# A change to a kernel

A Trainium2 kernel in Tile for eight cores. Each change is traced through the code before it is run; then its result is given, and at the end why.

## The inputs

From the reference program:

~~~python
kernel_name = 'mk_xattn_ffn_d1_seqx_r8_eff607'
~~~

The reference program's inputs, by name, type and shape, before any split over the cores:

~~~text
x: bfloat16 [64, 64, 128]
ctx_1024: bfloat16 [64, 64, 128]
L0_xattn_Wq: bfloat16 [128, 1024]
L0_xattn_Wk: bfloat16 [128, 1024]
L0_xattn_Wv: bfloat16 [128, 1024]
L0_xattn_Wo: bfloat16 [1024, 128]
L0_ffn_scale: bfloat16 [128]
L0_ffn_centroids: bfloat16 [8, 128]
L0_ffn_up_w: bfloat16 [8, 128, 512]
L0_ffn_down_w: bfloat16 [8, 256, 128]
~~~

## The kernel

This version passes the check below.

~~~python
import random
from contextlib import ExitStack
import concourse.bass as bass
from concourse import mybir
F32 = mybir.dt.float32
BF16 = mybir.dt.bfloat16
F16 = mybir.dt.float16
U32 = mybir.dt.uint32
ALU = mybir.AluOpType
ACT = mybir.ActivationFunctionType
AX = mybir.AxisListType
class Plan:
    SLOTS = 8
    SAME = 0.1
    CROSS = 0.2
    def __init__(self):
        self.ops = {}
    def op(self, key, cost, deps, fn, alloc=(), free=(), t=0, at=0.0, n=0):
        assert key not in self.ops, key
        for d in deps:
            assert d in self.ops, (key, d)
        self.ops[key] = dict(key=key, cost=cost, deps=list(deps), fn=fn, alloc=tuple(alloc), free=tuple(free), t=t, at=at, n=len(self.ops), code=2 * n)
    def order(self, bias, penalty=0.0, noise=0.0, rng=None):
        ops = self.ops
        level = {k: 0.0 for k in ops}
        users = {k: [] for k in ops}
        for k in reversed(list(ops)):
            o = ops[k]
            level[k] += min(o["cost"].values())
            for d in o["deps"]:
                users[d].append(k)
                level[d] = max(level[d], level[k] + 0.2)
        prio = {k: level[k] + bias * (3 - ops[k]["t"]) + (rng.uniform(-noise, noise) if rng else 0.0) for k in ops}
        readers = {}
        for k, o in ops.items():
            for s in o["free"]:
                readers[s] = readers.get(s, 0) + 1
        engine = {}
        done, where, start = {}, {}, {}
        slots = [0.0] * self.SLOTS
        code, block = 100, 0.3
        last_free = {}
        waiting = {k: len(o["deps"]) for k, o in ops.items()}
        ready = [k for k in ops if not waiting[k]]
        while ready:
            cands = []
            for k in ready:
                o = ops[k]
                need = len(o["alloc"])
                if need > len(slots):
                    continue
                slot = sorted(slots)[need - 1] if need else 0.0
                best = None
                for e, c in o["cost"].items():
                    b = max([engine.get(e, 0.0), slot, o["at"]] + [done[d] + (self.SAME if where[d] == e else self.CROSS) for d in o["deps"]])
                    if e == "T" and (code + o["code"]) // 256 > code // 256:
                        b = max(b, block + 3.65)
                    f = b + c + (penalty if e == "D" else 0.0)
                    if best is None or f < best[0]:
                        best = (f, b, e, b + c)
                cands.append((best[1], best[2], best[3], k))
            assert cands, "no slot"
            first = min(cands)
            near = [c for c in cands if c[1] == first[1] and c[0] <= first[0] + 0.08]
            b, e, f, k = max(near, key=lambda c: (prio[c[3]], -ops[c[3]]["n"]))
            o = ops[k]
            ready.remove(k)
            start[k], done[k], where[k], engine[e] = b, f, e, f
            if e == "T":
                if (code + o["code"]) // 256 > code // 256:
                    block = b
                code += o["code"]
            if o["alloc"]:
                slots = sorted(slots)[len(o["alloc"]):]
            for s in o["free"]:
                readers[s] -= 1
                last_free[s] = max(last_free.get(s, 0.0), f + 0.2)
                if not readers[s]:
                    slots.append(last_free[s])
            for u in users[k]:
                waiting[u] -= 1
                if not waiting[u]:
                    ready.append(u)
        assert len(done) == len(ops)
        self.done, self.start, self.where = done, start, where
        return sorted(ops, key=lambda k: (start[k], ops[k]["n"]))
    def search(self, trials):
        rng = random.Random(1)
        best = None
        for i in range(trials):
            args = (rng.uniform(0.5, 4.0), rng.uniform(0.0, 1.0), rng.choice((0.0, 0.5, 1.5)))
            order = self.order(*args, rng=rng)
            end = max(self.done.values())
            if best is None or end < best[0]:
                best = (end, order, dict(self.where))
        return best
    def emit(self, nc):
        eng = {"A": nc.scalar, "D": nc.vector, "P": nc.gpsimd, "T": nc.tensor}
        _, order, where = self.search(200)
        for k in order:
            self.ops[k]["fn"](eng.get(where[k]))
def input_shard_spec():
    b = (("core_a", "core_b", "hbm"), None, None)
    return {"x": b, "ctx_1024": b}
def kernel(tc, ins, outs):
    nc = tc.nc
    x, ctx = ins["x"], ins["ctx_1024"]
    out = outs[0]
    with ExitStack() as es:
        cst = es.enter_context(tc.sbuf_pool(name="cst", bufs=1))
        wk = es.enter_context(tc.sbuf_pool(name="wk", bufs=4))
        psum = es.enter_context(tc.psum_pool(name="psum", bufs=8))
        def bank(shape, dt=F32, name="pb"):
            return psum.tile(shape, dt, tag="b", name=name)
        xs = cst.tile([128, 4, 128], BF16, name="xs")
        cs = cst.tile([128, 4, 128], BF16, name="cs")
        wq = cst.tile([128, 1024], BF16, name="wq")
        wkk = cst.tile([128, 1024], BF16, name="wkk")
        wv = cst.tile([128, 1024], BF16, name="wv")
        wo = cst.tile([128, 8, 128], BF16, name="wo")
        upw = cst.tile([128, 8, 512], BF16, name="upw")
        dnw = cst.tile([128, 2, 8, 128], BF16, name="dnw")
        cen = cst.tile([8, 128], BF16, name="cen")
        scl = cst.tile([128, 1], BF16, name="scl")
        cv = ctx[:, :, :].flatten_outer_dims().rearrange("(t p) d -> p t d", p=128)
        xv = x[:, :, :].flatten_outer_dims().rearrange("(t p) d -> p t d", p=128)
        Wk, Wq = ins["L0_xattn_Wk"], ins["L0_xattn_Wq"]
        nc.sync.dma_start(out=cs[:, 0:2, :], in_=cv[:, 0:2, :])
        nc.scalar.dma_start(out=wkk[:, 0:512], in_=Wk[:, 0:512])
        nc.sync.dma_start(out=xs[:, 0:2, :], in_=xv[:, 0:2, :])
        nc.scalar.dma_start(out=wkk[:, 512:1024], in_=Wk[:, 512:1024])
        nc.sync.dma_start(out=wq[:], in_=Wq[:, :])
        nc.sync.dma_start(out=cs[:, 2:4, :], in_=cv[:, 2:4, :])
        nc.sync.dma_start(out=wv[:], in_=ins["L0_xattn_Wv"][:, :])
        nc.sync.dma_start(out=xs[:, 2:4, :], in_=xv[:, 2:4, :])
        nc.sync.dma_start(out=cen[:], in_=ins["L0_ffn_centroids"][:, :])
        nc.sync.dma_start(out=scl[:], in_=ins["L0_ffn_scale"][:].rearrange("(p o) -> p o", o=1))
        nc.sync.dma_start(out=wo[:], in_=ins["L0_xattn_Wo"][:, :].rearrange("(c p) d -> p c d", p=128))
        nc.sync.dma_start(out=upw[:], in_=ins["L0_ffn_up_w"][:, :, :].rearrange("e d h -> d e h"))
        for e in range(8):
            nc.sync.dma_start(out=dnw[:, :, e, :], in_=ins["L0_ffn_down_w"][e, :, :].rearrange("(c p) d -> p c d", p=128))
        first = nc.sync.partition_id() == 0
        identf = cst.tile([128, 128], F32, name="identf")
        ident = cst.tile([128, 128], BF16, name="ident")
        identh = cst.tile([128, 128], F16, name="identh")
        selb = cst.tile([128, 8, 128], BF16, name="selb")
        sele = cst.tile([64, 4, 128], F16, name="sele")
        halfid = cst.tile([128, 2, 64], BF16, name="halfid")
        idswap = cst.tile([128, 2, 64], F16, name="idswap")
        wks = cst.tile([128, 8, 2, 64], BF16, name="wks")
        wqs = cst.tile([128, 8, 2, 64], BF16, name="wqs")
        iota8 = cst.tile([128, 8], U32, name="iota8")
        onef = cst.tile([128, 128], F32, name="onef")
        warm = cst.tile([128, 512], BF16, name="warm")
        neghalf = cst.tile([128, 4], F32, name="neghalf")
        ones2 = cst.tile([128, 2], F16, name="ones2")
        wv4 = wv[:].rearrange("p (j h d) -> p h j d", j=8, h=2)
        cT = cst.tile([128, 4, 128], BF16, name="cT")
        xT = cst.tile([128, 4, 128], F16, name="xT")
        xn = cst.tile([128, 4, 128], F16, name="xn")
        st = cst.tile([128, 4, 6], F32, name="st")
        mv = cst.tile([128, 4, 2], F32, name="mv")
        ve = cst.tile([128, 4], F32, name="ve")
        rstd = cst.tile([128, 4], F32, name="rstd")
        cc = cst.tile([128, 3, 8], F32, name="cc")
        scf = cst.tile([128, 1], F32, name="scf")
        cb = cst.tile([128, 2, 8], F32, name="cb")
        mine = [cst.tile([128, 128], BF16, name=f"mine{t}") for t in range(4)]
        every = [nc.dram_tensor(f"every{t}", [8, 128, 128], BF16) for t in range(4)]
        ov = out[:, :, :].flatten_outer_dims().rearrange("(r t a b) d -> t a r (b d)", t=4, a=16, b=8)
        es.enter_context(tc.manual_schedule(engines={
            mybir.EngineType.PE, mybir.EngineType.Activation, mybir.EngineType.DVE, mybir.EngineType.Pool}))
        coll = es.enter_context(tc.collective(replica_groups=[list(range(8))], shared_outs=[e[:, :, :] for e in every], sems=4))
        P = Plan()
        ps = {}
        def copy(e, out_, in_):
            if e is nc.scalar:
                nc.scalar.copy(out_, in_)
            else:
                e.tensor_copy(out_, in_)
        halfid_rows = [halfid[:, b2, :] for b2 in range(2)]
        def setup():
            for name, at in (("dcs0", 2.7), ("dwk0", 2.9), ("dxs0", 3.3), ("dwk1", 3.7), ("dwq", 4.4), ("dcs1", 4.8), ("dwv", 5.5), ("dxs1", 6.0), ("dcen", 6.3)):
                P.op(name, {"-": 0}, [], lambda e: None, at=at)
            P.op("dwo", {"-": 0}, [], lambda e: None, at=7.6)
            P.op("dup", {"-": 0}, [], lambda e: None, at=10.8)
            P.op("ddn", {"-": 0}, [], lambda e: None, at=13.7)
            def memsets(e):
                e.memset(onef[:], 1.0)
                e.memset(warm[:], 0.0)
                e.memset(neghalf[:], -0.5)
                e.memset(ones2[:], 0.0)
                e.memset(ones2[0:64, 0:1], 1.0)
                e.memset(ones2[64:128, 1:2], 1.0)
            P.op("ms", {"D": 0.6}, [], memsets)
            P.op("io", {"P": 1.1}, [], lambda e: e.iota(iota8[:], pattern=[[1, 8]], base=0, channel_multiplier=0))
            P.op("idf", {"P": 0.25}, ["ms"], lambda e: e.affine_select(
                out=identf[:], in_=onef[:], pattern=[[-1, 128]], compare_op=ALU.is_equal, fill=0.0, base=0, channel_multiplier=1))
            def idents(e):
                e.tensor_copy(ident[:], identf[:])
                e.tensor_copy(identh[:], identf[:])
            P.op("ids", {"D": 0.28}, ["idf"], idents)
            def idents2(e):
                for b2 in range(2):
                    e.tensor_copy(halfid[:, b2, :], ident[:, b2 * 64 : b2 * 64 + 64])
                    e.tensor_copy(idswap[:, b2, :], ident[:, 64 - b2 * 64 : 128 - b2 * 64])
            P.op("ids2", {"D": 0.35}, ["ids"], idents2, at=4.0)
            def selects(e):
                for hf in range(2):
                    for hh in range(2):
                        c0 = hf * 64 + (hf ^ hh) * 32
                        e.tensor_copy(
                            selb[hf * 64 : hf * 64 + 64, :, hh * 64 : hh * 64 + 64],
                            ident[hf * 64 : hf * 64 + 64, c0 : c0 + 8].unsqueeze(2).to_broadcast([64, 8, 64]))
            def esel(e):
                for eh in range(2):
                    e.tensor_copy(
                        sele[eh * 32 : eh * 32 + 32, :, :],
                        ident[eh * 32 : eh * 32 + 32, eh * 32 : eh * 32 + 4].unsqueeze(2).to_broadcast([32, 4, 128]))
            P.op("sele", {"P": 1.1}, ["ids"], esel, at=12.0)
            P.op("sel", {"P": 2.2}, ["ids"], selects, at=5.5)
            def swap(dst, src, jh):
                def fn(e):
                    v = src[:].rearrange("p (j h d) -> p j h d", j=8, h=2)
                    for hf in range(2):
                        copy(e, dst[:, jh * 4 : jh * 4 + 4, hf, :], v[:, jh * 4 : jh * 4 + 4, 1 - hf, :])
                return fn
            for jh in range(2):
                P.op(f"wks{jh}", {"D": 0.25, "A": 0.62, "P": 0.65}, [f"dwk{jh}"], swap(wks, wkk, jh))
                P.op(f"wqs{jh}", {"D": 0.25, "A": 0.62, "P": 0.65}, ["dwq"], swap(wqs, wq, jh))
            def warmup(e):
                pw = bank([128, 512], F32, "pw")
                for i in range(5):
                    e.matmul(pw[:], lhsT=warm[:, 0:128], rhs=warm[:], start=True, stop=True)
            P.op("warm", {"T": 2.13}, ["ms"], warmup, at=0.9)
            for u in range(2):
                U = slice(2 * u, 2 * u + 2)
                def cT_mm(e, u=u):
                    pc = ps[f"pc{u}"] = bank([128, 2, 128], BF16, "pc")
                    for t in range(2):
                        e.transpose(pc[:, t, :], cs[:, 2 * u + t, :], ident[:])
                P.op(f"pc{u}", {"T": 0.22}, [f"dcs{u}", "ids", "warm"], cT_mm, alloc=[f"pc{u}"], t=2 * u, n=2)
                P.op(f"cT{u}", {"A": 0.27, "D": 0.2}, [f"pc{u}"], lambda e, u=u, U=U: copy(e, cT[:, U, :], ps[f"pc{u}"][:]), free=[f"pc{u}"], t=2 * u)
                def stats(e, u=u, U=U):
                    for t in range(2 * u, 2 * u + 2):
                        e.bn_stats(out=st[:, t, :], in_=xs[:, t, :])
                    for t in range(2 * u, 2 * u + 2):
                        e.bn_aggr(out=mv[:, t, :], in_=st[:, t, :])
                    e.tensor_scalar(out=ve[:, U], in0=mv[:, U, 1], scalar1=1e-5, scalar2=None, op0=ALU.add)
                P.op(f"st{u}", {"D": 0.75}, [f"dxs{u}"], stats, t=2 * u)
                P.op(f"rstd{u}", {"P": 0.7}, [f"st{u}", "ms"], lambda e, U=U: e.tensor_tensor(out=rstd[:, U], in0=ve[:, U], in1=neghalf[:, 0:2], op=ALU.pow), t=2 * u)
                def norm(e, u=u):
                    for t in range(2 * u, 2 * u + 2):
                        e.tensor_scalar(out=xn[:, t, :], in0=xs[:, t, :], scalar1=mv[:, t, 0:1], scalar2=rstd[:, t : t + 1], op0=ALU.subtract, op1=ALU.mult)
                P.op(f"xn{u}", {"D": 0.45}, [f"rstd{u}"], norm, t=2 * u)
                def xT_mm(e, u=u):
                    px = ps[f"px{u}"] = bank([128, 2, 128], F16, "px")
                    for t in range(2):
                        e.transpose(px[:, t, :], xn[:, 2 * u + t, :], identh[:])
                P.op(f"px{u}", {"T": 0.16}, [f"xn{u}", "ids"], xT_mm, alloc=[f"px{u}"], t=2 * u, n=2)
                P.op(f"xT{u}", {"D": 0.2, "A": 0.27}, [f"px{u}"], lambda e, u=u, U=U: copy(e, xT[:, U, :], ps[f"px{u}"][:]), free=[f"px{u}"], t=2 * u)
            def warmup2(e):
                pw = bank([128, 512], F32, "pw")
                e.matmul(pw[:], lhsT=warm[:, 0:128], rhs=warm[:], start=True, stop=True)
            P.op("warm2", {"T": 0.43}, ["pc0"], warmup2)
            def pcen_mm(e):
                pcen = ps["pcen"] = bank([128, 8], BF16, "pcen")
                e.transpose(pcen[:], cen[:], ident[0:8, 0:8])
            P.op("pcen", {"T": 0.1}, ["dcen", "ids"], pcen_mm, alloc=["pcen"], t=0)
            def cc_v(e):
                e.tensor_copy(scf[:], scl[:])
                e.tensor_copy(cc[:, 2, :], ps["pcen"][:])
                e.tensor_tensor(out=cc[:, 1, :], in0=cc[:, 2, :], in1=cc[:, 2, :], op=ALU.mult)
                e.tensor_scalar(out=cc[:, 0, :], in0=cc[:, 2, :], scalar1=scf[:, 0:1], scalar2=2.0, op0=ALU.mult, op1=ALU.mult)
            P.op("cc", {"D": 0.35}, ["pcen"], cc_v, free=["pcen"], t=0)
            def pcs_mm(e):
                pcs = ps["pcs"] = bank([128, 2, 8], F32, "pcs")
                e.matmul(pcs[:], lhsT=onef[:], rhs=cc[:, 0:2, :], start=True, stop=True)
            P.op("pcs", {"T": 0.15}, ["cc"], pcs_mm, alloc=["pcs"], t=0)
            P.op("cb", {"D": 0.08}, ["pcs"], lambda e: e.tensor_copy(cb[:], ps["pcs"][:]), free=["pcs"], t=0)
        def proj(u):
            for nm_, dst, w, ws, src, dep in (("pk", KTs, wkk, wks, cT, [f"cT{u}"]), ("pq", QTs, wq, wqs, xT, [f"xT{u}"])):
                for jq in range(4):
                    key = f"{nm_}{jq}.{u}"
                    def mm(e, jq=jq, key=key, w=w, ws=ws, src=src):
                        p = ps[key] = bank([128, 2, 2, 2, 64], F32, key[:3])
                        for b2 in range(2):
                            for j in range(2):
                                c = (jq * 2 + j) * 128
                                lhs = ws[:, jq * 2 + j, :, :].rearrange("p h d -> p (h d)") if b2 else w[:, c : c + 128]
                                e.matmul(p[:, j, b2, :, :], lhsT=lhs, rhs=src[:, 2 * u : 2 * u + 2, b2 * 64 : b2 * 64 + 64], start=True, stop=True)
                    P.op(key, {"T": 0.25}, dep + [f"w{nm_[1]}s{jq // 2}", "warm2"], mm, alloc=[key], t=2 * u, n=4)
                    P.op("e" + key, {"A": 0.48, "D": 0.6}, [key],
                         lambda e, jq=jq, key=key, dst=dst: copy(e, dst[u][:, jq * 2 : jq * 2 + 2, :, :, :], ps[key][:]), free=[key], t=2 * u)
        KTs = [cst.tile([128, 8, 2, 2, 64], F16, name=f"KT{u}") for u in range(2)]
        QTs = [cst.tile([128, 8, 2, 2, 64], F16, name=f"QT{u}") for u in range(2)]
        def prog(t):
            T = {}
            def tile(name, shape, dt):
                T[name] = wk.tile(shape, dt, name=name)
            for name, shape, dt in (
                ("V", [128, 2, 512], F16), ("nm", [128, 2, 32], BF16),
                ("nmT", [128, 64], BF16), ("PT", [128, 8, 2, 64], F16), ("r", [128, 8, 2], F32), ("on", [128, 8, 2, 64], F16),
                ("ot", [128, 8, 128], F16), ("x2", [128, 128], F32), ("s6", [128, 6], F32), ("m2", [128, 2], F32),
                ("v2", [128, 2], F32), ("rs", [128, 2], F32), ("x2T", [128, 128], F32), ("nmean", [128, 1], F32),
                ("s1", [128, 8], F32), ("sc", [128, 8], F32), ("mx8", [128, 8], F32), ("ix8", [128, 8], U32),
                ("maskp", [128, 2, 32], F16), ("xf", [128, 128], F16), ("mT", [64, 128], F16), ("mb", [128, 8, 128], F16), ("xfT", [128, 128], F16), ("z", [128, 128], F32),
                ("base", [128, 128], F32), ("mxT", [128, 8, 128], F16), ("th", [128, 2, 128], F32), ("u", [128, 2, 128], F32),
                ("h", [128, 2, 128], F16), ("hm", [128, 2, 8, 128], F16),
            ):
                tile(name, shape, dt)
            KT, QT = KTs[t // 2][:, :, :, t % 2, :], QTs[t // 2][:, :, :, t % 2, :]
            V, nm, nmT, PT, r, on, ot, x2 = (T[n] for n in "V nm nmT PT r on ot x2".split())
            s6, m2, v2, rs, x2T, nmean, s1, sc, mx8, ix8 = (T[n] for n in "s6 m2 v2 rs x2T nmean s1 sc mx8 ix8".split())
            maskp, xf, mT, mb, xfT, z, base, mxT, th, u, h, hm = (T[n] for n in "maskp xf mT mb xfT z base mxT th u h hm".split())
            def zero(e):
                e.memset(nm[:], 0.0)
                e.memset(maskp[:], 0.0)
            P.op(f"nm0s.{t}", {"P": 0.2}, [], zero, t=t)
            def op(key, cost, deps, fn, alloc=(), free=(), n=1):
                dd = [d[1:] if d[0] == "!" else f"{d}.{t}" for d in deps]
                P.op(f"{key}.{t}", cost, dd, fn, [f"{a}.{t}" for a in alloc], [f"{a}.{t}" for a in free], t=t, n=n)
            def mk(name, shape, dt=F32):
                b = ps[f"{name}.{t}"] = bank(shape, dt, name)
                return b
            def get(name):
                return ps[f"{name}.{t}"]
            for b2 in range(2):
                def pv_mm(e, b2=b2):
                    p = mk(f"pv{b2}", [128, 512])
                    for hh in range(2):
                        e.matmul(p[hh * 64 : hh * 64 + 64, :], lhsT=cT[:, t, b2 * 64 : b2 * 64 + 64], rhs=wv4[:, hh, :, :], start=True, stop=True)
                op(f"pv{b2}", {"T": 0.3}, [f"!cT{t // 2}", "!dwv"], pv_mm, alloc=[f"pv{b2}"], n=2)
                op(f"epv{b2}", {"A": 0.48, "D": 0.6}, [f"pv{b2}"], lambda e, b2=b2: copy(e, V[:, b2, :], get(f"pv{b2}")[:]), free=[f"pv{b2}"])
            def s_mm(e):
                p = [mk("s0", [128, 8, 64]), mk("s1", [128, 8, 64])]
                for j in range(8):
                    for b2 in range(2):
                        for hf in range(2):
                            e.matmul(
                                p[hf][b2 * 64 : b2 * 64 + 64, j, :],
                                lhsT=QT[hf * 64 : hf * 64 + 64, j, b2, :],
                                rhs=KT[hf * 64 : hf * 64 + 64, j, b2, :],
                                start=True, stop=True,
                            )
            op("s", {"T": 0.33}, [f"!epk{q}.{t // 2}" for q in range(4)] + [f"!epq{q}.{t // 2}" for q in range(4)], s_mm, alloc=["s0", "s1"], n=32)
            for hh in range(2):
                op(f"nm{hh}", {"D": 0.6}, ["s", "nm0s"], lambda e, hh=hh: e.tensor_reduce(
                    out=nm[:, hh, 0:8], in_=get(f"s{hh}")[:], axis=AX.X, op=ALU.max, negate=True), free=[f"s{hh}"])
            def pn_mm(e):
                p = mk("pn", [128, 64])
                for hf in range(2):
                    for b2 in range(2):
                        c = hf * 64 + b2 * 32
                        e.matmul(p[c : c + 32, :], lhsT=nm[:, hf, :], rhs=halfid_rows[b2], start=True, stop=True)
            op("pn", {"T": 0.14}, ["nm0", "nm1", "!ids2"], pn_mm, alloc=["pn"], n=4)
            op("nmT", {"D": 0.13, "A": 0.16}, ["pn"], lambda e: copy(e, nmT[:], get("pn")[:]), free=["pn"])
            def st_mm(e):
                p = [mk("st0", [128, 8, 64]), mk("st1", [128, 8, 64])]
                for j in range(8):
                    for hf in range(2):
                        e.matmul(p[hf][:, j, :], lhsT=selb[hf * 64 : hf * 64 + 64, j, :], rhs=nmT[hf * 64 : hf * 64 + 64, :],
                                 start=(j == 0), stop=False, skip_group_check=True)
                for j in range(8):
                    for hh in range(2):
                        for hf in range(2):
                            e.matmul(
                                p[hf][hh * 64 : hh * 64 + 64, j, :],
                                lhsT=KT[hf * 64 : hf * 64 + 64, j, hf ^ hh, :],
                                rhs=QT[hf * 64 : hf * 64 + 64, j, hf ^ hh, :],
                                start=False, stop=True, skip_group_check=True,
                            )
            op("st", {"T": 0.74}, ["nmT", "!sel"], st_mm, alloc=["st0", "st1"], n=48)
            for jb in range(2):
                op(f"PT{jb}", {"A": 0.48}, ["st"], lambda e, jb=jb: e.activation(
                    out=PT[:, :, jb, :], in_=get(f"st{jb}")[:], func=ACT.Exp, scale=0.125), free=[f"st{jb}"])
            def pd_mm(e):
                p = mk("pd", [128, 8, 2])
                for j in range(8):
                    e.matmul(p[:, j, :], lhsT=PT[:, j, :, :].rearrange("p h q -> p (h q)"), rhs=ones2[:], start=True, stop=True)
            op("pd", {"T": 0.2}, ["PT0", "PT1"], pd_mm, alloc=["pd"], n=8)
            op("r", {"D": 0.17}, ["pd"], lambda e: e.reciprocal(r[:], get("pd")[:]), free=["pd"])
            def o_mm(e):
                p = [mk("o0", [128, 8, 64]), mk("o1", [128, 8, 64])]
                for j in range(8):
                    for b2 in range(2):
                        for hh in range(2):
                            hf = b2 ^ hh
                            e.matmul(
                                p[hh][hf * 64 : hf * 64 + 64, j, :],
                                lhsT=PT[hh * 64 : hh * 64 + 64, j, hf, :],
                                rhs=V[hh * 64 : hh * 64 + 64, b2, j * 64 : j * 64 + 64],
                                start=True, stop=True,
                            )
            op("o", {"T": 0.33}, ["PT0", "PT1", "epv0", "epv1", "pd"], o_mm, alloc=["o0", "o1"], n=32)
            for hh in range(2):
                op(f"on{hh}", {"D": 0.6}, ["o", "r"], lambda e, hh=hh: e.tensor_tensor(
                    out=on[:, :, hh, :], in0=get(f"o{hh}")[:], in1=r[:, :, hh].unsqueeze(2).to_broadcast([128, 8, 64]), op=ALU.mult), free=[f"o{hh}"])
            for jh in range(2):
                def pot_mm(e, jh=jh):
                    p = mk(f"pot{jh}", [128, 4, 128], F16)
                    for j in range(4):
                        e.transpose(p[0:64, j, :], on[:, jh * 4 + j, 0, :], identh[:])
                        e.transpose(p[64:128, j, :], on[:, jh * 4 + j, 1, :], idswap[:].rearrange("p h d -> p (h d)"))
                op(f"pot{jh}", {"T": 0.28}, ["on0", "on1", "!ids2"], pot_mm, alloc=[f"pot{jh}"], n=8)
                op(f"ot{jh}", {"D": 0.33, "A": 0.48}, [f"pot{jh}"], lambda e, jh=jh: copy(e, ot[:, jh * 4 : jh * 4 + 4, :], get(f"pot{jh}")[:]), free=[f"pot{jh}"])
            def py_mm(e):
                p = mk("py", [128, 128])
                for j in range(8):
                    e.matmul(p[:], lhsT=ot[:, j, :], rhs=wo[:, j, :], start=(j == 0), stop=(j == 7))
            op("py", {"T": 0.53}, ["ot0", "ot1", "!dwo"], py_mm, alloc=["py"], n=8)
            def x2_v(e):
                e.tensor_tensor(out=x2[:], in0=get("py")[:], in1=xs[:, t, :], op=ALU.add)
            op("x2", {"D": 0.2}, ["py"], x2_v, free=["py"])
            op("bns", {"D": 0.2}, ["x2"], lambda e: e.bn_stats(out=s6[:], in_=x2[:]))
            op("bna", {"D": 0.07}, ["bns"], lambda e: e.bn_aggr(out=m2[:], in_=s6[:]))
            def v2_v(e):
                e.tensor_scalar(out=v2[:, 0:1], in0=m2[:, 1:2], scalar1=1.0 + 1e-6, scalar2=1e-11, op0=ALU.mult, op1=ALU.add)
                e.tensor_scalar(out=v2[:, 1:2], in0=m2[:, 1:2], scalar1=1e-5, scalar2=None, op0=ALU.add)
            op("stat2", {"D": 0.14}, ["bna"], v2_v)
            op("rs", {"P": 0.66}, ["stat2"], lambda e: e.tensor_tensor(out=rs[:], in0=v2[:], in1=neghalf[:, 0:2], op=ALU.pow))
            op("pxt", {"T": 0.2}, ["x2"], lambda e: e.transpose(mk("pxt", [128, 128])[:], x2[:], identf[:]), alloc=["pxt"])
            op("x2T", {"A": 0.16, "D": 0.2}, ["pxt"], lambda e: copy(e, x2T[:], get("pxt")[:]), free=["pxt"])
            op("psr", {"T": 0.14}, ["x2T", "!cc"], lambda e: e.matmul(mk("psr", [128, 8])[:], lhsT=x2T[:], rhs=cc[:, 0, :], start=True, stop=True), alloc=["psr"])
            def nmean_v(e):
                e.tensor_scalar(out=nmean[:], in0=m2[:, 0:1], scalar1=-1.0, scalar2=None, op0=ALU.mult)
            op("nmean", {"D": 0.07}, ["bna"], nmean_v)
            op("s1", {"D": 0.14}, ["psr", "nmean", "!cb"], lambda e: e.scalar_tensor_tensor(
                out=s1[:], in0=cb[:, 0, :], scalar=nmean[:], in1=get("psr")[:], op0=ALU.mult, op1=ALU.add), free=["psr"])
            op("sc", {"D": 0.14}, ["s1", "rs"], lambda e: e.scalar_tensor_tensor(
                out=sc[:], in0=s1[:], scalar=rs[:, 0:1], in1=cb[:, 1, :], op0=ALU.mult, op1=ALU.subtract))
            op("mx8", {"D": 0.08}, ["sc"], lambda e: e.max(out=mx8[:], in_=sc[:]))
            op("ix8", {"D": 0.08}, ["mx8"], lambda e: e.max_index(out=ix8[:], in_max=mx8[:], in_values=sc[:]))
            op("route", {"D": 0.08}, ["ix8", "!io", "nm0s"], lambda e: e.tensor_tensor(
                out=maskp[:, :, 0:4], in0=iota8[:].rearrange("p (a b) -> p a b", a=2), in1=ix8[:, 0:1].unsqueeze(2).to_broadcast([128, 2, 4]), op=ALU.is_equal))
            op("xf", {"D": 0.26}, ["rs"], lambda e: e.tensor_scalar(
                out=xf[:], in0=x2[:], scalar1=m2[:, 0:1], scalar2=rs[:, 0:1], op0=ALU.subtract, op1=ALU.mult))
            op("mt", {"T": 0.1}, ["route", "!ids"], lambda e: e.transpose(mk("mt", [64, 128], F16)[:], maskp[:].rearrange("p a b -> p (a b)"), identh[:]), alloc=["mt"])
            op("mT", {"D": 0.13, "A": 0.16}, ["mt"], lambda e: copy(e, mT[:], get("mt")[:]), free=["mt"])
            def mb_mm(e):
                p = [mk("mb0", [128, 4, 128]), mk("mb1", [128, 4, 128])]
                for i in range(4):
                    for eh in range(2):
                        e.matmul(p[eh][:, i, :], lhsT=sele[eh * 32 : eh * 32 + 32, i, :], rhs=mT[eh * 32 : eh * 32 + 32, :], start=True, stop=True)
            op("mbm", {"T": 0.35}, ["mT", "!sele"], mb_mm, alloc=["mb0", "mb1"], n=8)
            op("xft", {"T": 0.1}, ["xf", "!ids"], lambda e: e.transpose(mk("xft", [128, 128], F16)[:], xf[:], identh[:]), alloc=["xft"])
            def xfT_v(e):
                if e is nc.scalar:
                    e.mul(xfT[:], get("xft")[:], scf[:, 0:1])
                else:
                    e.tensor_scalar(out=xfT[:], in0=get("xft")[:], scalar1=scf[:, 0:1], scalar2=None, op0=ALU.mult)
            op("xfT", {"D": 0.16, "A": 0.25}, ["xft", "!cc"], xfT_v, free=["xft"])
            for eh in range(2):
                E4 = slice(eh * 4, eh * 4 + 4)
                op(f"mb{eh}", {"A": 0.48, "D": 0.6}, ["mbm"], lambda e, eh=eh, E4=E4: copy(e, mb[:, E4, :], get(f"mb{eh}")[:]), free=[f"mb{eh}"])
                op(f"mxT{eh}", {"D": 0.33, "P": 1.2}, [f"mb{eh}", "xfT"], lambda e, E4=E4: e.tensor_tensor(
                    out=mxT[:, E4, :], in0=mb[:, E4, :], in1=xfT[:].unsqueeze(1).to_broadcast([128, 4, 128]), op=ALU.mult))
            for g, nm_ in ((1, "pg"), (0, "pa")):
                def pu_mm(e, g=g, nm_=nm_):
                    p = mk(nm_, [128, 2, 128])
                    for c in range(2):
                        cw = (2 * g + c) * 128
                        for i in range(8):
                            e.matmul(p[:, c, :], lhsT=upw[:, i, cw : cw + 128], rhs=mxT[:, i, :], start=(i == 0), stop=(i == 7))
                op(nm_, {"T": 1.06}, ["mxT0", "mxT1", "!dup"], pu_mm, alloc=[nm_], n=16)
            op("th", {"A": 0.26}, ["pg"], lambda e: e.activation(out=th[:], in_=get("pg")[:], func=ACT.Tanh, scale=0.5))
            op("u", {"D": 0.34}, ["th"], lambda e: e.scalar_tensor_tensor(
                out=u[:], in0=th[:], scalar=1.0, in1=get("pg")[:], op0=ALU.add, op1=ALU.mult), free=["pg"])
            op("h", {"D": 0.34}, ["u", "pa"], lambda e: e.tensor_tensor(out=h[:], in0=u[:], in1=get("pa")[:], op=ALU.mult), free=["pa"])
            for c in range(2):
                for eh in range(2):
                    E4 = slice(eh * 4, eh * 4 + 4)
                    op(f"hm{c}{eh}", {"D": 0.33, "P": 1.2}, ["h", f"mb{eh}"], lambda e, c=c, E4=E4: e.tensor_tensor(
                        out=hm[:, c, E4, :], in0=mb[:, E4, :], in1=h[:, c, :].unsqueeze(1).to_broadcast([128, 4, 128]), op=ALU.mult))
            for eh in range(2):
                def dn_mm(e, eh=eh):
                    p = mk("pys", [128, 128]) if eh == 0 else get("pys")
                    for c in range(2):
                        for i in range(eh * 4, eh * 4 + 4):
                            e.matmul(p[:], lhsT=hm[:, c, i, :], rhs=dnw[:, c, i, :], start=(eh == 0 and c == 0 and i == 0), stop=(eh == 1 and c == 1 and i == 7))
                op(f"dn{eh}", {"T": 0.53}, [f"hm0{eh}", f"hm1{eh}", "!ddn"] + (["dn0"] if eh else []), dn_mm, alloc=["pys"] if eh == 0 else [], n=8)
            def base_p(e):
                e.tensor_scalar(out=z[:], in0=x2[:], scalar1=m2[:, 0:1], scalar2=rs[:, 1:2], op0=ALU.subtract, op1=ALU.mult)
                e.tensor_tensor(out=base[:], in0=z[:], in1=x2[:], op=ALU.add)
            op("base", {"P": 1.2}, ["rs"], base_p)
            op("mine", {"D": 0.2}, ["dn1", "base"], lambda e: e.scalar_tensor_tensor(
                out=mine[t][:], in0=get("pys")[:], scalar=0.5, in1=base[:], op0=ALU.mult, op1=ALU.add), free=["pys"])
            def send(e):
                inc = coll.remote_dma_broadcast_einops(every[t][:, :, :], mine[t][:], remote_sem=coll.sems[t], repeat="R p f -> S R p f")
                coll.wait_inc(coll.sems[t], inc, acquire=[every[t][:, :, :]])
                nc.sync.dma_start(out=ov[t], in_=every[t][:, :, :].rearrange("r (a b) d -> a r (b d)", a=16), cond=first)
            op("send", {"P": 0.3}, ["mine"], send)
            op("bcast", {"X": 0.73}, ["send"], lambda e: None)
            P.op(f"issue.{t}", {"S%d" % t: 1.1}, [f"bcast.{t}"], lambda e: None, t=t)
            op("out", {"X": 0.79}, ["issue"], lambda e: None)
        setup()
        for u in range(2):
            proj(u)
            prog(2 * u)
            prog(2 * u + 1)
        P.emit(nc)
~~~

## The check

Each version is built for the chip and then run in the instruction-level simulator with its race detector on. The run must end, and the outputs must be finite and agree with the reference within bounds. A version can fail by a data race, a semaphore race, a deadlock, NaN or inf, wrong values, a read of memory that it has not written, or a refusal by the build. The simulator fills memory that was never written with NaN and refuses most reads of bytes that still belong to an earlier tile. Tile gives a tile its slot at its first write; tiles of one tag take their slots in the order in which the code first writes them, while other ready work may be reordered; a deadlock over slots is found when the kernel is built.

## Change 1, to the kernel above

~~~diff
--- before.py
+++ after.py
@@ -143,12 +143,9 @@
         identf = cst.tile([128, 128], F32, name="identf")
         ident = cst.tile([128, 128], BF16, name="ident")
         identh = cst.tile([128, 128], F16, name="identh")
-        selb = cst.tile([128, 8, 128], BF16, name="selb")
         sele = cst.tile([64, 4, 128], F16, name="sele")
-        halfid = cst.tile([128, 2, 64], BF16, name="halfid")
-        idswap = cst.tile([128, 2, 64], F16, name="idswap")
-        wks = cst.tile([128, 8, 2, 64], BF16, name="wks")
-        wqs = cst.tile([128, 8, 2, 64], BF16, name="wqs")
+        halfid = cst.tile([128, 64], BF16, name="halfid")
+        ones = cst.tile([128, 64], BF16, name="ones")
         iota8 = cst.tile([128, 8], U32, name="iota8")
         onef = cst.tile([128, 128], F32, name="onef")
         warm = cst.tile([128, 512], BF16, name="warm")
@@ -178,7 +175,6 @@
                 nc.scalar.copy(out_, in_)
             else:
                 e.tensor_copy(out_, in_)
-        halfid_rows = [halfid[:, b2, :] for b2 in range(2)]
         def setup():
             for name, at in (("dcs0", 2.7), ("dwk0", 2.9), ("dxs0", 3.3), ("dwk1", 3.7), ("dwq", 4.4), ("dcs1", 4.8), ("dwv", 5.5), ("dxs1", 6.0), ("dcen", 6.3)):
                 P.op(name, {"-": 0}, [], lambda e: None, at=at)
@@ -189,6 +185,7 @@
                 e.memset(onef[:], 1.0)
                 e.memset(warm[:], 0.0)
                 e.memset(neghalf[:], -0.5)
+                e.memset(ones[:], 1.0)
                 e.memset(ones2[:], 0.0)
                 e.memset(ones2[0:64, 0:1], 1.0)
                 e.memset(ones2[64:128, 1:2], 1.0)
@@ -202,32 +199,15 @@
             P.op("ids", {"D": 0.28}, ["idf"], idents)
             def idents2(e):
                 for b2 in range(2):
-                    e.tensor_copy(halfid[:, b2, :], ident[:, b2 * 64 : b2 * 64 + 64])
-                    e.tensor_copy(idswap[:, b2, :], ident[:, 64 - b2 * 64 : 128 - b2 * 64])
-            P.op("ids2", {"D": 0.35}, ["ids"], idents2, at=4.0)
-            def selects(e):
-                for hf in range(2):
-                    for hh in range(2):
-                        c0 = hf * 64 + (hf ^ hh) * 32
-                        e.tensor_copy(
-                            selb[hf * 64 : hf * 64 + 64, :, hh * 64 : hh * 64 + 64],
-                            ident[hf * 64 : hf * 64 + 64, c0 : c0 + 8].unsqueeze(2).to_broadcast([64, 8, 64]))
+                    H = slice(b2 * 64, b2 * 64 + 64)
+                    e.tensor_copy(halfid[H, :], ident[H, H])
+            P.op("ids2", {"D": 0.18, "P": 0.5}, ["ids"], idents2, at=4.0)
             def esel(e):
                 for eh in range(2):
                     e.tensor_copy(
                         sele[eh * 32 : eh * 32 + 32, :, :],
                         ident[eh * 32 : eh * 32 + 32, eh * 32 : eh * 32 + 4].unsqueeze(2).to_broadcast([32, 4, 128]))
             P.op("sele", {"P": 1.1}, ["ids"], esel, at=12.0)
-            P.op("sel", {"P": 2.2}, ["ids"], selects, at=5.5)
-            def swap(dst, src, jh):
-                def fn(e):
-                    v = src[:].rearrange("p (j h d) -> p j h d", j=8, h=2)
-                    for hf in range(2):
-                        copy(e, dst[:, jh * 4 : jh * 4 + 4, hf, :], v[:, jh * 4 : jh * 4 + 4, 1 - hf, :])
-                return fn
-            for jh in range(2):
-                P.op(f"wks{jh}", {"D": 0.25, "A": 0.62, "P": 0.65}, [f"dwk{jh}"], swap(wks, wkk, jh))
-                P.op(f"wqs{jh}", {"D": 0.25, "A": 0.62, "P": 0.65}, ["dwq"], swap(wqs, wq, jh))
             def warmup(e):
                 pw = bank([128, 512], F32, "pw")
                 for i in range(5):
@@ -279,28 +259,27 @@
             P.op("pcs", {"T": 0.15}, ["cc"], pcs_mm, alloc=["pcs"], t=0)
             P.op("cb", {"D": 0.08}, ["pcs"], lambda e: e.tensor_copy(cb[:], ps["pcs"][:]), free=["pcs"], t=0)
         def proj(u):
-            for nm_, dst, w, ws, src, dep in (("pk", KTs, wkk, wks, cT, [f"cT{u}"]), ("pq", QTs, wq, wqs, xT, [f"xT{u}"])):
+            for nm_, dst, w, src, dep in (("pk", KTs, wkk, cT, [f"cT{u}"]), ("pq", QTs, wq, xT, [f"xT{u}"])):
                 for jq in range(4):
                     key = f"{nm_}{jq}.{u}"
-                    def mm(e, jq=jq, key=key, w=w, ws=ws, src=src):
-                        p = ps[key] = bank([128, 2, 2, 2, 64], F32, key[:3])
-                        for b2 in range(2):
-                            for j in range(2):
-                                c = (jq * 2 + j) * 128
-                                lhs = ws[:, jq * 2 + j, :, :].rearrange("p h d -> p (h d)") if b2 else w[:, c : c + 128]
-                                e.matmul(p[:, j, b2, :, :], lhsT=lhs, rhs=src[:, 2 * u : 2 * u + 2, b2 * 64 : b2 * 64 + 64], start=True, stop=True)
-                    P.op(key, {"T": 0.25}, dep + [f"w{nm_[1]}s{jq // 2}", "warm2"], mm, alloc=[key], t=2 * u, n=4)
+                    def mm(e, jq=jq, key=key, w=w, src=src):
+                        p = ps[key] = bank([128, 2, 256], F32, key[:3])
+                        for j in range(2):
+                            c = (jq * 2 + j) * 128
+                            e.matmul(p[:, j, :], lhsT=w[:, c : c + 128], rhs=src[:, 2 * u : 2 * u + 2, :], start=True, stop=True)
+                    wdep = f"dwk{jq // 2}" if nm_ == "pk" else "dwq"
+                    P.op(key, {"T": 0.27}, dep + [wdep, "warm2"], mm, alloc=[key], t=2 * u, n=2)
                     P.op("e" + key, {"A": 0.48, "D": 0.6}, [key],
-                         lambda e, jq=jq, key=key, dst=dst: copy(e, dst[u][:, jq * 2 : jq * 2 + 2, :, :, :], ps[key][:]), free=[key], t=2 * u)
-        KTs = [cst.tile([128, 8, 2, 2, 64], F16, name=f"KT{u}") for u in range(2)]
-        QTs = [cst.tile([128, 8, 2, 2, 64], F16, name=f"QT{u}") for u in range(2)]
+                         lambda e, jq=jq, key=key, dst=dst: copy(e, dst[u][:, jq * 2 : jq * 2 + 2, :], ps[key][:]), free=[key], t=2 * u)
+        KTs = [cst.tile([128, 8, 256], F16, name=f"KT{u}") for u in range(2)]
+        QTs = [cst.tile([128, 8, 256], F16, name=f"QT{u}") for u in range(2)]
         def prog(t):
             T = {}
             def tile(name, shape, dt):
                 T[name] = wk.tile(shape, dt, name=name)
             for name, shape, dt in (
-                ("V", [128, 2, 512], F16), ("nm", [128, 2, 32], BF16),
-                ("nmT", [128, 64], BF16), ("PT", [128, 8, 2, 64], F16), ("r", [128, 8, 2], F32), ("on", [128, 8, 2, 64], F16),
+                ("V", [128, 2, 512], F16), ("nm", [128, 2, 8], BF16),
+                ("dg", [128, 2, 8, 64], BF16), ("PT", [128, 8, 2, 64], F16), ("r", [128, 8, 2], F32), ("on", [128, 8, 2, 64], F16),
                 ("ot", [128, 8, 128], F16), ("x2", [128, 128], F32), ("s6", [128, 6], F32), ("m2", [128, 2], F32),
                 ("v2", [128, 2], F32), ("rs", [128, 2], F32), ("x2T", [128, 128], F32), ("nmean", [128, 1], F32),
                 ("s1", [128, 8], F32), ("sc", [128, 8], F32), ("mx8", [128, 8], F32), ("ix8", [128, 8], U32),
@@ -309,14 +288,13 @@
                 ("h", [128, 2, 128], F16), ("hm", [128, 2, 8, 128], F16),
             ):
                 tile(name, shape, dt)
-            KT, QT = KTs[t // 2][:, :, :, t % 2, :], QTs[t // 2][:, :, :, t % 2, :]
-            V, nm, nmT, PT, r, on, ot, x2 = (T[n] for n in "V nm nmT PT r on ot x2".split())
+            KT, QT = (z_[t // 2][:].rearrange("p j (t b q) -> p j t b q", t=2, b=2)[:, :, t % 2, :, :] for z_ in (KTs, QTs))
+            V, nm, dg, PT, r, on, ot, x2 = (T[n] for n in "V nm dg PT r on ot x2".split())
             s6, m2, v2, rs, x2T, nmean, s1, sc, mx8, ix8 = (T[n] for n in "s6 m2 v2 rs x2T nmean s1 sc mx8 ix8".split())
             maskp, xf, mT, mb, xfT, z, base, mxT, th, u, h, hm = (T[n] for n in "maskp xf mT mb xfT z base mxT th u h hm".split())
             def zero(e):
-                e.memset(nm[:], 0.0)
                 e.memset(maskp[:], 0.0)
-            P.op(f"nm0s.{t}", {"P": 0.2}, [], zero, t=t)
+            P.op(f"nm0s.{t}", {"P": 0.1}, [], zero, t=t)
             def op(key, cost, deps, fn, alloc=(), free=(), n=1):
                 dd = [d[1:] if d[0] == "!" else f"{d}.{t}" for d in deps]
                 P.op(f"{key}.{t}", cost, dd, fn, [f"{a}.{t}" for a in alloc], [f"{a}.{t}" for a in free], t=t, n=n)
@@ -329,7 +307,7 @@
                 def pv_mm(e, b2=b2):
                     p = mk(f"pv{b2}", [128, 512])
                     for hh in range(2):
-                        e.matmul(p[hh * 64 : hh * 64 + 64, :], lhsT=cT[:, t, b2 * 64 : b2 * 64 + 64], rhs=wv4[:, hh, :, :], start=True, stop=True)
+                        e.matmul(p[hh * 64 : hh * 64 + 64, :], lhsT=cT[:, t, b2 * 64 : b2 * 64 + 64], rhs=wv4[:, hh ^ b2, :, :], start=True, stop=True)
                 op(f"pv{b2}", {"T": 0.3}, [f"!cT{t // 2}", "!dwv"], pv_mm, alloc=[f"pv{b2}"], n=2)
                 op(f"epv{b2}", {"A": 0.48, "D": 0.6}, [f"pv{b2}"], lambda e, b2=b2: copy(e, V[:, b2, :], get(f"pv{b2}")[:]), free=[f"pv{b2}"])
             def s_mm(e):
@@ -345,32 +323,27 @@
                             )
             op("s", {"T": 0.33}, [f"!epk{q}.{t // 2}" for q in range(4)] + [f"!epq{q}.{t // 2}" for q in range(4)], s_mm, alloc=["s0", "s1"], n=32)
             for hh in range(2):
-                op(f"nm{hh}", {"D": 0.6}, ["s", "nm0s"], lambda e, hh=hh: e.tensor_reduce(
-                    out=nm[:, hh, 0:8], in_=get(f"s{hh}")[:], axis=AX.X, op=ALU.max, negate=True), free=[f"s{hh}"])
-            def pn_mm(e):
-                p = mk("pn", [128, 64])
-                for hf in range(2):
-                    for b2 in range(2):
-                        c = hf * 64 + b2 * 32
-                        e.matmul(p[c : c + 32, :], lhsT=nm[:, hf, :], rhs=halfid_rows[b2], start=True, stop=True)
-            op("pn", {"T": 0.14}, ["nm0", "nm1", "!ids2"], pn_mm, alloc=["pn"], n=4)
-            op("nmT", {"D": 0.13, "A": 0.16}, ["pn"], lambda e: copy(e, nmT[:], get("pn")[:]), free=["pn"])
+                op(f"nm{hh}", {"D": 0.6}, ["s"], lambda e, hh=hh: e.tensor_reduce(
+                    out=nm[:, hh, :], in_=get(f"s{hh}")[:], axis=AX.X, op=ALU.max, negate=True), free=[f"s{hh}"])
+                op(f"dg{hh}", {"D": 0.34, "P": 1.1}, [f"nm{hh}", "!ids2"], lambda e, hh=hh: e.tensor_tensor(
+                    out=dg[:, hh, :, :], in0=halfid[:].unsqueeze(1).to_broadcast([128, 8, 64]), in1=nm[:, hh, :].unsqueeze(2).to_broadcast([128, 8, 64]), op=ALU.mult))
             def st_mm(e):
                 p = [mk("st0", [128, 8, 64]), mk("st1", [128, 8, 64])]
-                for j in range(8):
-                    for hf in range(2):
-                        e.matmul(p[hf][:, j, :], lhsT=selb[hf * 64 : hf * 64 + 64, j, :], rhs=nmT[hf * 64 : hf * 64 + 64, :],
-                                 start=(j == 0), stop=False, skip_group_check=True)
+                for hh in range(2):
+                    for b2 in range(2):
+                        e.matmul(p[b2][hh * 64 : hh * 64 + 64, :, :], lhsT=ones[b2 * 64 : b2 * 64 + 64, :], rhs=dg[b2 * 64 : b2 * 64 + 64, b2 ^ hh, :, :],
+                                 start=True, stop=False, skip_group_check=True)
                 for j in range(8):
                     for hh in range(2):
                         for hf in range(2):
+                            b2 = hf ^ hh
                             e.matmul(
-                                p[hf][hh * 64 : hh * 64 + 64, j, :],
-                                lhsT=KT[hf * 64 : hf * 64 + 64, j, hf ^ hh, :],
-                                rhs=QT[hf * 64 : hf * 64 + 64, j, hf ^ hh, :],
+                                p[b2][hh * 64 : hh * 64 + 64, j, :],
+                                lhsT=KT[hf * 64 : hf * 64 + 64, j, b2, :],
+                                rhs=QT[hf * 64 : hf * 64 + 64, j, b2, :],
                                 start=False, stop=True, skip_group_check=True,
                             )
-            op("st", {"T": 0.74}, ["nmT", "!sel"], st_mm, alloc=["st0", "st1"], n=48)
+            op("st", {"T": 0.6}, ["dg0", "dg1"], st_mm, alloc=["st0", "st1"], n=36)
             for jb in range(2):
                 op(f"PT{jb}", {"A": 0.48}, ["st"], lambda e, jb=jb: e.activation(
                     out=PT[:, :, jb, :], in_=get(f"st{jb}")[:], func=ACT.Exp, scale=0.125), free=[f"st{jb}"])
@@ -379,16 +352,20 @@
                 for j in range(8):
                     e.matmul(p[:, j, :], lhsT=PT[:, j, :, :].rearrange("p h q -> p (h q)"), rhs=ones2[:], start=True, stop=True)
             op("pd", {"T": 0.2}, ["PT0", "PT1"], pd_mm, alloc=["pd"], n=8)
-            op("r", {"D": 0.17}, ["pd"], lambda e: e.reciprocal(r[:], get("pd")[:]), free=["pd"])
+            def r_v(e):
+                p = get("pd")
+                e.reciprocal(r[0:64, :, :], p[0:64, :, :])
+                for hf in range(2):
+                    e.reciprocal(r[64:128, :, hf], p[64:128, :, 1 - hf])
+            op("r", {"D": 0.4}, ["pd"], r_v, free=["pd"])
             def o_mm(e):
                 p = [mk("o0", [128, 8, 64]), mk("o1", [128, 8, 64])]
                 for j in range(8):
                     for b2 in range(2):
                         for hh in range(2):
-                            hf = b2 ^ hh
                             e.matmul(
-                                p[hh][hf * 64 : hf * 64 + 64, j, :],
-                                lhsT=PT[hh * 64 : hh * 64 + 64, j, hf, :],
+                                p[b2 ^ hh][b2 * 64 : b2 * 64 + 64, j, :],
+                                lhsT=PT[hh * 64 : hh * 64 + 64, j, b2, :],
                                 rhs=V[hh * 64 : hh * 64 + 64, b2, j * 64 : j * 64 + 64],
                                 start=True, stop=True,
                             )
@@ -400,9 +377,8 @@
                 def pot_mm(e, jh=jh):
                     p = mk(f"pot{jh}", [128, 4, 128], F16)
                     for j in range(4):
-                        e.transpose(p[0:64, j, :], on[:, jh * 4 + j, 0, :], identh[:])
-                        e.transpose(p[64:128, j, :], on[:, jh * 4 + j, 1, :], idswap[:].rearrange("p h d -> p (h d)"))
-                op(f"pot{jh}", {"T": 0.28}, ["on0", "on1", "!ids2"], pot_mm, alloc=[f"pot{jh}"], n=8)
+                        e.transpose(p[:, j, :], on[:, jh * 4 + j, :, :].rearrange("p h d -> p (h d)"), identh[:])
+                op(f"pot{jh}", {"T": 0.28}, ["on0", "on1"], pot_mm, alloc=[f"pot{jh}"], n=4)
                 op(f"ot{jh}", {"D": 0.33, "A": 0.48}, [f"pot{jh}"], lambda e, jh=jh: copy(e, ot[:, jh * 4 : jh * 4 + 4, :], get(f"pot{jh}")[:]), free=[f"pot{jh}"])
             def py_mm(e):
                 p = mk("py", [128, 128])
~~~

### Trace

1. The diff, in order.
- Constants: `selb`, `idswap`, `wks`, `wqs` go; `halfid` shrinks to [128, 64]; `ones` [128, 64] BF16 is new.
- `setup`: `ones` gets a memset; `idents2` fills the new `halfid`; `selects` and `swap` go.
- `proj`: two matmuls of 256 columns per bank; `KTs`/`QTs` become [128, 8, 256].
- `prog`: `nm` is [128, 2, 8], `dg` replaces `nmT`, and `KT`/`QT` are rearranged views.
- `pv`: the weight half is `hh ^ b2`.
- `nm`/`pn`/`nmT` become `nm`/`dg`; the `pn` bank goes.
- `st_mm`: four seed matmuls over `ones`, then 32 score matmuls into `p[b2]`.
- `r_v`: three reciprocals. `o_mm`: destination `p[b2 ^ hh]` at partitions `b2*64`. `pot`: one full transpose per j.

2. Names and space. Does a dependency still name a removed op? `sel`, `wks*`, `wqs*`, `pn`, `nmT` appear in no remaining list. `nm0s` still exists for `route`, and `ids2` precedes `dg`. Removed constants exceed the added `ones`, while `dg` adds 2048 bytes in four slots and `nm`/`nmT` shrink. Removed `wks` and `wqs` are 2048 bytes each, `selb` 2048. Net growth is small, so no space sum is needed.

3. New constants. `e.memset(ones[:], 1.0)` covers all 128 partitions in `ms`. `ident` depends on `idf`, which depends on `ms`. `e.tensor_copy(halfid[H, :], ident[H, H])`: at b2 = 0 it copies rows 0-63, columns 0-63; at b2 = 1, rows 64-127, columns 64-127. Each is a 64-wide identity, and both halves are written before `dg` reads. VectorE or GpSimd may run it, all in SBUF. Closed.

4. `proj`. At jq = 0 the matmuls take `w[:, 0:128]` and `w[:, 128:256]`; at jq = 3, columns 768 and 896. The output is 256 fp32 columns per j, or 512 for the bank, 2048 bytes: one bank. The rhs is [128, 2, 128] against a flat [128, 256] output. Is that form refused? `pv_mm` already gives a flat 512-column output for an rhs of [128, 8, 64], with equal element counts, and that code builds. The copy writes [128, 2, 256] to the same shape. The view `(t b q)` splits 256 as 2*2*64 and selects t % 2, matching the source order of tile and row. Partition half `hf` now always holds head `hf`.

5. Max and `dg`. In `s_mm`, `p[hf][b2*64...]` receives Q and K of half `hf`, block `b2`. So `nm[b2*64+q, hf, j]` is minus the maximum for head `hf`. `dg[:, hh, :, :]` is [128, 8, 64], halfid broadcast over j times nm broadcast over q, giving a diagonal. The operands are SBUF BF16, legal on VectorE and GpSimd. Each product is nm times 0 or 1, so exact. All of `dg` is written before `st`, which waits on `dg0` and `dg1`.

6. `st_mm` values. The seed at (hh, b2) sums `dg[b2 half, b2 ^ hh]` over q, leaving nm of head `b2 ^ hh` in every row of `p[b2][hh*64...]`. Later, `b2 = hf ^ hh` means hf = b2 ^ hh, so the score written there has the same head. Does `start=True` on the second half clear the first? The PSUM page of the Trainium skill limits the cleared region to the bank times the quadrants written: hh = 0 touches quadrants 0-1 and hh = 1 quadrants 2-3. All 512 columns get bits set, so later matmuls add. The arithmetic closes.

7. `V`, `r`, `o`. PT half `hh`, block b2 holds head `b2 ^ hh`; `pv` uses `wv4[:, hh ^ b2, ...]`, the same head. `pd[b2*64+q, j, hh]` is the denominator of that head. For rows 0-63 head = hh; for rows 64-127 `r[..., hf]` takes column `1 - hf`. `o` goes to bank `b2 ^ hh`, its head. Both halves of `on` thus sit on matching rows, and one transpose with `identh` gives (h d) on 128 partitions, the row order of `wo`. `r` is fully written: rows 0-63 at once, rows 64-127 for hf = 0 and 1. Values close.

8. Which row tile writes which bank? A K = 64 operand starting at partition 0 or 64 selects a row half of the array. Before the change, each bank had one row half: `s` bank hf from half hf, `st` bank hf from half hf, `o` bank hh from half hh. `mbm` likewise keeps eh with eh. `s` still does so.

9. Now `st`, by hand:
- seeds: (hh 0, b2 0) row half 0, bank st0, partitions 0-63; (0, 1) half 1, st1, 0-63; (1, 0) half 0, st0, 64-127; (1, 1) half 1, st1, 64-127.
- j = 0: (hh 0, hf 0) half 0, st0, 0-63; (0, 1) half 1, st1, 0-63; (1, 0) half 0, **st1**, 64-127; (1, 1) half 1, **st0**, 64-127.
- j = 4 and j = 7 repeat this pattern at columns 256 and 448.

The score (1, 0) from row half 0 writes st1, partitions 64-127, where the 512-column seed (1, 1) from row half 1 was issued three matmuls earlier. They share bank and quadrants 2-3. Also, (0, 1) writes st1 from half 1 immediately before (1, 0) writes st1 from half 0.

10. Does anything order them? All are in one `st_mm` on TensorE with no wait between them; only the queue order remains. The TensorE page of the Trainium skill says that matmuls on different row groups overlap, though they start and end in program order. Its PSUM page says that different row tiles may not access one bank at the same time and that software must synchronise them, with a collision measured for one bank and quadrant. Tile's same-bank ordering gives two TensorE instructions queue order only, which is not enough across row tiles. The suspicion stands: st0 and st1 each take unordered writes from both halves.

11. `o_mm` at j = 0: (b2 0, hh 0) half 0, o0, 0-63; (0, 1) half 1, o1, 0-63; (1, 0) half 0, o1, 64-127; (1, 1) half 1, o0, 64-127. Each bank again has both row halves, here in different quadrants. By the stricter wording this is a second conflict; by the per-quadrant measurement it may be harmless.

12. Weighing: names, shapes, written bytes, heads and accumulation bits all close. What remains is that removing the swapped weights broke the one-row-half-per-bank rule. The overlap of step 9 shares bank and quadrant on every schedule and comes first, before `o`. The forecast is a PSUM bank conflict between matmuls of `st_mm`. The doubt is whether the detector checks row tiles; otherwise the values are right.

Verdict before the run: it fails with a data race (chance of passing: 24 in 100).

### Result

The version failed with a data race.

~~~text
concourse.bass_interp.WorkerRaceCondition: Worker process crashed during simulation: 1 (exit code 1), 2 (exit code 1), 3 (exit code 1), 4 (exit code 1), 5 (exit code 1), 6 (exit code 1), 7 (exit code 1), 8 (exit code 1)
Worker 1 raised bass_rust.PsumBankConflict: PSUM bank conflict (core 0): PE WRITE(st1_519) and the earlier PE WRITE(st1_519) both use PSUM bank 5, partitions 64-95, and nothing orders them: the earlier instruction is PE instruction #262 and engine PE is only synchronized with PE instructions through #236. PSUM collision: two Tensor Engine matmuls from different row tiles (stationary operands at SBUF partitions 64 and 0, tiling mode 64x64) write the same PSUM bank quadrant (partitions 64-127 and 64-127) without ordering. The PE array runs different row tiles of one tiling mode concurrently; on  [cut]
Prior Instruction I-523 :  PE Matmult out=[dt.float32@st1_519_set+32768:[[512, 64], [1, 512]]] in=[dt.bfloat16@dg_171_set+65536:[[1024, 64], [1, 512]], dt.bfloat16@ones_140_set+4096:[[64, 64], [1, 64]]] start_tensor_calc=True stop_tensor_calc=False tile_size=(64, 64) tile_position=(64, 64) ldweights=False  layer=timed_kernel
Current Instruction I-526 :  PE Matmult out=[dt.float32@st1_519_set+32768:[[512, 64], [1, 64]]] in=[dt.float16@QT0_167_set+64:[[2048, 64], [1, 64]], dt.float16@KT0_165_set+64:[[2048, 64], [1, 64]]] start_tensor_calc=False stop_tensor_calc=True tile_size=(64, 64) tile_position=(0, 64) ldweights=False  layer=timed_kernel
Prior Instruction Traceback:
File "kernel.py", line 477, in kernel
P.emit(nc)
File "kernel.py", line 101, in emit
self.ops[k]["fn"](eng.get(where[k]))
File "kernel.py", line 334, in st_mm
e.matmul(p[b2][hh * 64 : hh * 64 + 64, :, :], lhsT=ones[b2 * 64 : b2 * 64 + 64, :], rhs=dg[b2 * 64 : b2 * 64 + 64, b2 ^ hh, :, :
~~~

## Trying a fix

Step 9 found it: the message's prior I-523 is the seed (1, 1), tile_position (64, 64); current I-526 is score (1, 0), position (0, 64), both into st1. Seeds follow b2, scores follow hf, so a repair must take seeds out of mode 64x64.

~~~diff
--- before.py
+++ after.py
@@ -146,5 +146,5 @@
         sele = cst.tile([64, 4, 128], F16, name="sele")
         halfid = cst.tile([128, 64], BF16, name="halfid")
-        ones = cst.tile([128, 64], BF16, name="ones")
+        ones = cst.tile([128, 2, 64], BF16, name="ones")
         iota8 = cst.tile([128, 8], U32, name="iota8")
         onef = cst.tile([128, 128], F32, name="onef")
@@ -186,5 +186,7 @@
                 e.memset(warm[:], 0.0)
                 e.memset(neghalf[:], -0.5)
-                e.memset(ones[:], 1.0)
+                e.memset(ones[:], 0.0)
+                e.memset(ones[0:64, 0, :], 1.0)
+                e.memset(ones[64:128, 1, :], 1.0)
                 e.memset(ones2[:], 0.0)
                 e.memset(ones2[0:64, 0:1], 1.0)
@@ -332,5 +334,5 @@
                 for hh in range(2):
                     for b2 in range(2):
-                        e.matmul(p[b2][hh * 64 : hh * 64 + 64, :, :], lhsT=ones[b2 * 64 : b2 * 64 + 64, :], rhs=dg[b2 * 64 : b2 * 64 + 64, b2 ^ hh, :, :],
+                        e.matmul(p[b2][hh * 64 : hh * 64 + 64, :, :], lhsT=ones[:, b2, :], rhs=dg[:, b2 ^ hh, :, :],
                                  start=True, stop=False, skip_group_check=True)
                 for j in range(8):
~~~

Each seed now contracts over all 128 rows, with zeros masking the other block, so its values stay. It occupies both row halves and belongs to another tiling mode than the scores. Among scores, each bank and partition half keeps one row half; the same holds in o_mm, whose halves meet only in different quadrants. The extra 128 bytes are small. The risk is a detector that also flags a change of mode, or whole banks in o_mm. Chance of passing: 77 in 100.

The patched version passed the check.

The run confirms that seeds over 128 rows leave no conflict the detector reports; the patched version was not run on a chip. The patch cures the fault: a seed over 128 rows is no longer a row tile of the scores' tiling mode. "a repair must take seeds out of mode 64x64" is false: `s_mm` could write the scores of head hf and block b2 to bank b2 at partitions `hf * 64`. The reductions would then leave that head's maxima in half hf of `nm`, at index b2, and the seeds could stay 64 rows deep, taken from half hf like the scores.

## Why change 1 failed

The rule that decides the case is on the Trainium skill's PSUM page: TensorE writes from different row tiles of one tiling mode must not land unordered in one bank and quadrant.

The kernel before the change was protected because `p[hf]` took both seeds and scores from half hf.

The fault is real on a chip too: the page reports error 1004 for such writes at four or more columns.

The trace in hindsight. The forecast was right, and step 9 decided it. The doubt in step 12 about whether the detector checks row tiles is settled: it does. Step 11's pairing, `p[b2 ^ hh][b2 * 64 : b2 * 64 + 64, j, :]`, still stands in the patched version, and the scores of `st_mm` likewise write the two partition halves of each bank from different row halves. That version passes, so the detector accepts two row tiles in different quadrants of one bank. On a chip that stays open: the vendor's wording forbids different row tiles in one bank, while the measured collision was in one bank and quadrant.

To carry over. When a change re-pairs stationary row halves with PSUM destinations, list for each bank and quadrant the row half of every matmul that writes it, seed matmuls included. Queue order does not separate two row tiles of one tiling mode.
